# A change to a kernel

A Trainium2 kernel in raw Bass. Each change is traced through the code before it is run; then its result is given, and at the end why.

## The inputs

The reference program's inputs, by name, type and shape:

~~~text
x: float32 [12500, 32]
src: int32 [400000]
dst: int32 [400000]
edge_attr_4: float32 [400000, 4]
edge_attr_8: float32 [400000, 8]
L0_gnn_W1: float32 [8, 64]
L0_gnn_b1: float32 [64]
L0_gnn_W2: float32 [64, 64]
L0_gnn_b2: float32 [64]
L0_gnn_W3: float32 [64, 256]
L0_gnn_b3: float32 [256]
L0_gnn_Ws: float32 [8, 8]
L0_gnn_Wv: float32 [8, 8]
L1_gnn_attn_w: float32 [64]
~~~

## The kernel

This version passes the check below. Parts that the changes do not touch are left out, as marked.

~~~python
from contextlib import ExitStack
import concourse.bass as bass
from concourse import mybir
ALU = mybir.AluOpType
ACT = mybir.ActivationFunctionType
AX = mybir.AxisListType.X
F32 = mybir.dt.float32
I32 = mybir.dt.int32
P = 128
N, D = 12500, 32
E = 400000
T = E // P
MUL, NB, HR = 8, 8, 64
NTP = 4 * MUL * MUL
GT = 6
GC = GT * P
HC = GC // 2
SLOTS = 4
HALF = SLOTS // 2
ITERS = T // (GT * SLOTS)
CT = SLOTS * GT
PIECE = 8
LAST = ITERS * SLOTS
LAST_T = ITERS * CT
REST = T - LAST_T
# ... lines 26 to 28 left out
NJ = 98
NPAD = P * NJ
LASTJ = N - (P - 1) * NJ
FIRSTS = 800
ROW = E // FIRSTS
SEARCHES = 101
assert 0 < LASTJ <= NJ and NJ + 2 <= SEARCHES < ITERS and SEARCHES % 2 == 1
TW = D + 1
SW = D + 2
BT = 25
BLOCKS = T // BT
PAIRS = BLOCKS // 2
assert BLOCKS == 2 * PAIRS + 1
NBATCH = 7
BJ = NJ // NBATCH
SJ = 512 // D
PT = 2
GT1 = BT - PT
PC = PT * P
BC = BJ * TW
ROUND = 12582912.0
assert NBATCH * BJ == NJ and BC <= 512 and PT <= 3
TPAD = (ITERS + 1) * SLOTS * GT
# ... lines 52 to 57 stand in the diff
EPS = 1e-5
def build(nc, x, x_wide, x_t, src, src_pe, src_rows, dst, dst_firsts, dst_edges, sh, radial_t, w1, b1, w2, b2, w3, b3, w_self,
          attn, base, nodes, out):
    dst_v = dst.rearrange("(p t) -> p t", p=P)
    dst_rows = dst.rearrange("(r c) -> r c", c=ROW)
    scan0 = nc.dram_tensor("scan0", (E, D), F32, kind="Internal").ap()
    scan1 = nc.dram_tensor("scan1", (E, SW), F32, kind="Internal").ap()
    table = nc.dram_tensor("table", (NPAD, TW), F32, kind="Internal").ap()
    qrows = nc.dram_tensor("qrows", (BLOCKS + 2, PC), F32, kind="Internal").ap()
    starts = nc.dram_tensor("starts", (E, 1), F32, kind="Internal").ap()
    scan0_v = scan0.rearrange("(p t) d -> p t d", p=P)
# ... lines 69 to 76 stand in the diff
        def pb(name, shape):
            return ctx.enter_context(nc.psum_tensor(name, shape, F32))
        def sem(name):
            return ctx.enter_context(nc.semaphore(name))
        w1s = sb("w1s", [2 * NB, P])
        b1s = sb("b1s", [P, 1])
        w2s = sb("w2s", [P, P])
# ... lines 84 to 87 left out
        bases = sb("bases", [P, 1 + BJ + NBATCH + 1])
        iota = bases[:, 1:1 + BJ]
        near_bias = bases[:, 1 + BJ:1 + BJ + NBATCH]
        one = bases[:, 1 + BJ + NBATCH:]
        ident = sb("ident", [P, P])
        big = sb("big", [P, TPAD * 4])
        sh_v = big[:, :].rearrange("p (c k t) -> p c k t", k=4, t=CT)
        xts = big[0:D, 0:NPAD].rearrange("d (j p) -> d j p", j=NJ)
        pen = big[:, 0:T]
        fill = big[:, T:2 * T]
# ... lines 98 to 104 stand in the diff
        hid2 = early[:, SLOTS * HC:2 * SLOTS * HC].rearrange("p (b c) -> p b c", b=2)
        rows = early[:, 2 * SLOTS * HC:2 * SLOTS * HC + SLOTS * GT * XW].rearrange("p (k t c) -> p k t c", k=SLOTS, t=GT)
        near = [early[:, i * PC:(i + 1) * PC] for i in range(2)]
        qb = [early[:, (2 + i) * PC:(3 + i) * PC] for i in range(2)]
        hot = [early[:, 4 * PC + i * NBATCH * PC:4 * PC + (i + 1) * NBATCH * PC].rearrange("p (g e) -> p g e", g=NBATCH)
               for i in range(2)]
        hid1 = sb("hid1", [P, HC])
        hv = sb("hv", [P, 2, HALF * GT, 3 * MUL])
        bprod = sb("bprod", [P, HALF * GT, 3, MUL])
        PA = GT * MUL * 3 * MUL
        prod_f = sb("prod", [P, 2 * 2 * PA])
        prod_a = [prod_f[:, 2 * i * PA:(2 * i + 1) * PA] for i in range(2)]
        prod_b = [prod_f[:, (2 * i + 1) * PA:(2 * i + 2) * PA] for i in range(2)]
        red = sb("red", [P, NC, MUL, CT])
        tmp = sb("tmp", [P, 3, MUL, CT])
        msgs_f = sb("msgs", [P, 120 * D])
        sums_f = sb("sums", [P, 120 * D])
        keep8 = sb("keep8", [P, 2, PIECE * CT])
        def msgs(m, tiles):
# ... lines 124 to 136 stand in the diff
        junk = sb("junk", [P, FIRSTS])
        nodes_s = sb("nodes_s", [P, SEARCHES + 1])
        firsts_less = sb("firsts_less", [P, SEARCHES + 1])
        junk_row = sb("junk_row", [P, ROW])
        half_firsts = sb("half_firsts", [P, 1])
        row_i = sb("row_i", [P, 1], I32)
        dst_row = sb("dst_row", [P, ROW], I32)
        rows_all = [sb(f"rows_all{i}", [P, NJ + 1]) for i in range(2)]
        cnt_all = sb("cnt_all", [P, SEARCHES])
        upto = [sb(f"upto{i}", [P, NJ + 1]) for i in range(2)]
        end_f = sb("end_f", [P, NJ])
        end_i = sb("end_i", [P, NJ], I32)
        start_i = sb("start_i", [P, NJ], I32)
        deg = sb("deg", [P, NJ])
        has = sb("has", [P, NJ])
        has_w = sb("has_w", [P, NJ])
        firsts_r = sb("firsts_r", [TW, P], I32)
        lasts_r = sb("lasts_r", [TW, P], I32)
        cont_r = sb("cont_r", [TW, P])
        chain_r = sb("chain_r", [TW, P])
        contpen_r = sb("contpen_r", [TW, P])
        chainpen_r = sb("chainpen_r", [TW, P])
        fcount = sb("fcount", [P, 1])
        first_i = sb("first_i", [P, 1], I32)
        cr = [sb(f"cr{i}", [TW, P]) for i in range(6)]
        carry = sb("carry", [P, 2, TW])
        ends = sb("ends", [P, 2, TW])
        edge_row = sb("edge_row", [P, SW])
        edge_new = sb("edge_new", [P, SW])
        pm = sb("pm", [P, 4])
        agg0 = msgs_f[:, 0:NJ * D].rearrange("p (j w) -> p j w", j=NJ)
        agg1 = msgs_f[:, 0:NJ * SW].rearrange("p (j w) -> p j w", j=NJ)
# ... lines 169 to 175 stand in the diff
        score = sb("score", [P, 2, BT])
        diff = sb("diff", [P, 2, BT])
        got_f = [msgs_f[:, i * TW * BT:(i + 1) * TW * BT] for i in range(2)]
        got = [a.rearrange("p (f t) -> p f t", t=BT) for a in got_f]
        decay_f = msgs_f[:, 2 * TW * BT:3 * TW * BT]
        decay = decay_f.rearrange("p (f t) -> p f t", t=BT)
        enter1 = sb("enter1", [P, 1])
        run_at, run_size = 2 * BT * TW, 2 * (BT + 1) * SW
        run = prod_f[:, run_at:run_at + run_size].rearrange("p (k t w) -> p k t w", k=2, w=SW)
        picked_at = run_at + run_size
        picked = [prod_f[:, picked_at + i * BC:picked_at + (i + 1) * BC].rearrange("p (a w) -> p a w", a=BJ)
                  for i in range(2)]
        hid = pb("hid", [P, 2, 512])
        tpw = [pb(f"tpw{i}", [P, 3 * 512]) for i in range(2)]
        def tpw_v(b):
            return tpw[b][:, 0:GT * NTP].rearrange("p (t c) -> p t c", t=GT)
        acc_f = [tpw[i][:, 0:TW * BT] for i in range(2)]
        acc = [a.rearrange("p (f t) -> p f t", t=BT) for a in acc_f]
# ... lines 194 to 200 stand in the diff
        idx_in = [sem(f"idx_in{i}") for i in range(2)]
        rad_in = [sem(f"rad_in{i}") for i in range(2)]
        rows_in = [sem(f"rows_in{i}") for i in range(2)]
        layers_done, hid_ready = sem("layers_done"), sem("hid_ready")
        tpw_ready, tpw_used = sem("tpw_ready"), sem("tpw_used")
        hv_ready, bprod_ready, b_ready = sem("hv_ready"), sem("bprod_ready"), sem("b_ready")
        red_ready, scaled, msgs_ready = sem("red_ready"), sem("scaled"), sem("msgs_ready")
        sums_ready, sums_stored = sem("sums_ready"), [sem(f"sums_stored{i}") for i in range(2)]
        entered = sem("entered")
        keep_ready, keep8_ready, scanned = sem("keep_ready"), sem("keep8_ready"), sem("scanned")
        firsts_counted, row_ready, dst_row_in = sem("firsts_counted"), sem("row_ready"), sem("dst_row_in")
        row_counted = sem("row_counted")
        vec_step, masks_ready, nodes_ready = sem("vec_step"), sem("masks_ready"), sem("nodes_ready")
        to_pe, from_pe, to_act, from_act = sem("to_pe"), sem("from_pe"), sem("to_act"), sem("from_act")
        x_t_in, self_ready = sem("x_t_in"), sem("self_ready")
        edge_row_in, edge_row_out = sem("edge_row_in"), sem("edge_row_out")
        edge_new_ready = sem("edge_new_ready")
        batch_in = [[sem(f"batch{l}_in{i}") for i in range(NBATCH)] for l in range(2)]
        h1_ready, table_out, starts_out = sem("h1_ready"), sem("table_out"), sem("starts_out")
        fill_in, out_ready, out_stored = sem("fill_in"), sem("out_ready"), sem("out_stored")
        idx1_in = [sem(f"idx1_in{i}") for i in range(2)]
        ring_in = [sem(f"ring_in{i}") for i in range(2)]
        ring_used, block_step, exp_ready, row0_ready = sem("ring_used"), sem("block_step"), sem("exp_ready"), sem("row0_ready")
        pe_edges_in, qrows_ready, qrows_out = sem("pe_edges_in"), sem("qrows_ready"), sem("qrows_out")
        qb_in = [sem(f"qb_in{i}") for i in range(2)]
        near_ready, hot_ready = sem("near_ready"), sem("hot_ready")
        found_ready, found_used = sem("found_ready"), sem("found_used")
        mask_ready, picked_ready = sem("mask_ready"), sem("picked_ready")
        run_ready, run_stored = sem("run_ready"), [sem(f"run_stored{i}") for i in range(2)]
        decay_ready = sem("decay_ready")
        added, scanned1 = sem("added"), sem("scanned1")
        block = ctx.enter_context(nc.Block())
        @block.sync
        def _(sp):
# ... lines 235 to 242 stand in the diff
                sp.dma_start(b1s[units, :], b1).then_inc(weights_in, 16)
                sp.dma_start(b2s[units, :], b2).then_inc(weights_in, 16)
            sp.wait_ge(blocks_cleared, 2)
            for half in range(2):
# ... lines 247 to 270 stand in the diff
                    at = it * (SLOTS * HC) + (SLOTS + h * HALF) * HC
                    sp.wait_ge(rows_in[h], it * (16 * GT * HALF) + 16 * GT * HALF)
                    sp.dma_start(idx[:, h * HALF:(h + 1) * HALF, :],
                                 src[:, bass.ds(nxt, HALF * GT)]).then_inc(idx_in[h], 16)
                    sp.wait_ge(layers_done, it * SLOTS + (h + 1) * HALF)
                    sp.dma_start(rad[:, h * HALF:(h + 1) * HALF, :],
                                 radial_t[:, bass.ds(at, HALF * HC)]).then_inc(rad_in[h], 16)
            def store_sums(it, m):
                sp.wait_ge(sums_ready, it + 1)
                sp.dma_start(scan0_v[:, bass.ds(it * CT, CT), :], sums[m]).then_inc(sums_stored[m], 16)
            sp.wait_ge(qrows_ready, 1)
            sp.dma_start(qrows, row_q).then_inc(qrows_out, 16)
# ... lines 283 to 293 left out
            sp.dma_start(scan0_v[:, LAST_T:T, :], sums[0][:, 0:REST, :]).then_inc(sums_stored[0], 16)
            for h in range(2):
                sp.wait_ge(rad_in[h], 16 * (ITERS + 1))
            sp.wait_ge(qrows_out, 16)
            for b in range(NBATCH):
                sp.wait_ge(h1_ready, b + 1)
                if b == 0:
                    for k in range(2):
                        sp.dma_start(qb[k], qrows[k:k + 1, :].to_broadcast([P, PC])).then_inc(qb_in[k], 16)
                sp.dma_start(table_v[:, b * BJ:(b + 1) * BJ, :],
                             h1[0:P, b * BJ:(b + 1) * BJ, :]).then_inc(table_out, 16)
            sp.wait_ge(starts_out, 16 * NJ)
            sp.wait_ge(self_ready, -(-NJ // SJ))
            sp.dma_start(fill, starts_v).then_inc(fill_in, 16)
            def next_block(b, pair, k):
                sp.wait_ge(near_ready, b * NBATCH + NBATCH)
                sp.dma_start(qb[k], qrows[bass.ds(b + 2, 1), :].to_broadcast([P, PC])).then_inc(qb_in[k], 16)
                sp.wait_ge(ring_in[k], pair * (16 * GT1) + 16 * GT1)
                sp.dma_start(idx1[:, k, :], src[:, bass.ds(b * BT + 2 * BT, BT)]).then_inc(idx1_in[k], 16)
            def store_block(b, k):
                sp.wait_ge(run_ready, b + 1)
                sp.dma_start(scan1_v[:, bass.ds(b * BT, BT), :], run[:, k, 1:BT + 1, :])\
                  .then_inc(run_stored[k], 16)
            with sp.Fori(0, PAIRS) as pair:
                for k in range(2):
                    next_block(pair * 2 + k, pair, k)
                    store_block(pair * 2 + k, k)
# ... lines 321 to 332 stand in the diff
            for k in range(2):
                sp.wait_ge(qb_in[k], 16 * (PAIRS + 1))
        @block.gpsimd
        def _(pool):
            def gather(dest, source, index):
                return pool.indirect_dma_start(out=dest, out_offset=None, in_=source,
# ... lines 339 to 356 left out
            def gather_block(b, pair, k):
                pool.wait_ge(ring_used, b + 1)
                pool.wait_ge(found_ready, b * PT + 2 * PT)
                pool.wait_ge(idx1_in[k], pair * 16 + 16)
                pool.nop(nofuse=True)
                for t in range(GT1):
                    gather(ring[:, k, t, :], table[:, :], idx1[:, k, t:t + 1]).then_inc(ring_in[k], 16)
# ... lines 364 to 368 left out
            def gather_nodes(agg, scan, layer):
                for j in range(NJ):
                    gather(agg[:, j, :], scan[:, :], end_i[:, j:j + 1])\
                        .then_inc(batch_in[layer][j // BJ], 16)
# ... lines 373 to 387 left out
            pool.affine_select(out=ident[:, :], in_=ident[:, :], compare_op=ALU.not_equal, fill=1.0,
                               base=0, pattern=[[-1, P]], channel_multiplier=1).then_inc(ident_ready, 1)
# ... lines 390 to 396 left out
            for j in range(NJ):
                if j % BJ == 0:
                    pool.wait_ge(h1_ready, j // BJ + 1)
# ... lines 400 to 404 left out
            gather_block(BLOCKS - 1, PAIRS, 0)
# ... lines 406 to 410 left out
        def _(pe):
# ... lines 412 to 416 left out
                pe.wait_ge(hid_ready, g + 1)
                pe.matmul(hid[:, 1, 0:HC], w2s[:, :], hid1[:, :], start=True, stop=True)
                layer1((it + 1) if k == SLOTS - 1 else it, (k + 1) % SLOTS)
            def layer3(g, b):
                pe.wait_ge(tpw_used, g + 1)
                for t in range(GT):
# ... lines 423 to 433 stand in the diff
                    layer3(g, k % 2)
                    layers(g + 2, it + 1 if k + 2 >= SLOTS else it, (k + 2) % SLOTS)
            layer3(LAST, 0)
            turns = [0]
            def turn(out_ap, in_ap, size):
                turns[0] += 1
# ... lines 440 to 445 left out
            pe.wait_ge(x_in, 16 * 3)
            pe.wait_ge(tpw_used, LAST + 3)
            for j in range(NJ):
# ... lines 449 to 452 left out
                if at == SJ - 1 or j == NJ - 1:
                    mm.then_inc(self_ready, 1)
            def find_rows(b, k):
                pe.wait_ge(hot_ready, b * NBATCH + NBATCH + 2)
                for i in range(PT):
                    pe.wait_ge(found_used, b * PT + i + 1)
                    for g in range(NBATCH):
                        mm = pe.matmul(found[i][:, 0:BC], hot[k][:, g, i * P:(i + 1) * P],
                                       h1[:, g * BJ:(g + 1) * BJ, :].rearrange("p j w -> p (j w)"),
# ... lines 462 to 465 left out
            turn(hid[0:1, 1, 0:P], filled[:, T - 1:T], P)
# ... lines 467 to 470 left out
            turn(hid[0:TW, 1, 0:P], ends[:, 0, :], P)
            turn(hid[0:TW, 1, P:2 * P], ends[:, 1, :], P)
            turn(hid[:, 1, 0:TW], cr[5][:, :], TW)
            turn(hid[:, 1, P:P + TW], cr[4][:, :], TW)
        @block.scalar
        def _(act):
# ... lines 477 to 490 left out
            def count_firsts(it):
                act.activation(junk[:, :], firsts[:, :], ACT.Sign, bias=nodes_s[:, bass.ds(it + 1, 1)], scale=-1.0,
                               accum_out=firsts_less[:, bass.ds(it + 1, 1)]).then_inc(firsts_counted, 1)
            def choose_row(it):
                act.wait_ge(firsts_counted, it + 1)
                act.nop(nofuse=True)
                act.activation(row_i[:, :], firsts_less[:, bass.ds(it, 1)], ACT.Relu, bias=half_firsts[:, :],
                               scale=0.5).then_inc(row_ready, 1)
            def count_row(it):
                act.wait_ge(dst_row_in, it * 16 + 16)
                act.nop(nofuse=True)
# ... lines 502 to 515 stand in the diff
                               ACT.Copy).then_inc(keep8_ready, 1)
            def collect(it, m, before, tiles):
                act.wait_ge(scanned, it + 2)
                act.wait_ge(sums_stored[m], before * 16 + 16)
                act.activation(sums[m][:, 0:tiles, :], msgs(m, tiles).rearrange("p d t -> p t d"), ACT.Copy)\
                   .then_inc(sums_ready, 1)
            def iteration(it, m, before, searching, ahead=HALF):
                for k in range(SLOTS):
                    g = it * SLOTS + k
                    hidden(g + 2, k % 2)
                    if k % HALF == HALF - 1:
# ... lines 527 to 544 stand in the diff
                iteration(pair * 2 + 2, 0, pair, True)
            with act.Fori(SEARCHES // 2, ITERS // 2 - 1) as pair:
                iteration(pair * 2 + 1, 1, pair, False)
                iteration(pair * 2 + 2, 0, pair, False)
            iteration(ITERS - 1, 1, ITERS // 2 - 1, False, 1)
            collect(ITERS - 1, 1, ITERS // 2 - 1, CT)
            spread_keep(ITERS, 0, REST)
# ... lines 552 to 559 left out
            def exponents(b, k):
# ... lines 561 to 563 left out
                act.activation(decay[:, :, 1:], diff[:, 0, 1:].unsqueeze(1).to_broadcast([P, TW, BT - 1]), ACT.Exp)\
                   .then_inc(decay_ready, 1)
            def rows_out(b, k):
                act.wait_ge(scanned1, b + 1)
                act.activation(run[:, k, 1:, 0:TW], got[k].rearrange("p f t -> p t f"), ACT.Copy)\
                   .then_inc(run_ready, 1)
            def one_hot(b, pair, k):
                act.wait_ge(qb_in[k], pair * 16 + 16)
                act.wait_ge(found_ready, b * PT + PT)
# ... lines 573 to 590 left out
            exponents(BLOCKS - 1, 0)
            rows_out(BLOCKS - 1, 0)
# ... lines 593 to 598 left out
        def _(dve):
            done = [0]
            def link(ins):
                done[0] += 1
                ins.then_inc(vec_step, 1)
                dve.wait_ge(vec_step, done[0])
            asked = {"pe": 0, "act": 0}
            def turned(n=1):
                asked["pe"] += n
                dve.wait_ge(from_pe, asked["pe"])
            def applied(n=1):
                asked["act"] += n
                dve.wait_ge(from_act, asked["act"])
# ... lines 612 to 622 stand in the diff
                dve.sem_inc(sums_stored[m], 16)
            dve.sem_inc(ring_used, 2)
            dve.sem_inc(found_used, PT)
            dve.sem_inc(found_ready, 2 * PT)
            dve.sem_inc(hot_ready, 2)
            for k in range(2):
                dve.sem_inc(run_stored[k], 16)
            def slot(integers, quotient, temporary):
                link(dve.tensor_copy(quotient, integers))
                link(dve.tensor_scalar(temporary, quotient, 1.0 / BJ, -(BJ - 1) / (2.0 * BJ), ALU.mult, ALU.add))
                link(dve.tensor_scalar(temporary, temporary, ROUND, None, ALU.add))
                return dve.tensor_scalar(temporary, temporary, -ROUND, None, ALU.add)
# ... lines 635 to 653 stand in the diff
                dve.wait_ge(hv_ready, n + 1)
                dve.tensor_tensor(
                    bprod[:, 0:tiles, :, :], hv[:, h, 0:tiles, :].rearrange("p t (i u) -> p t i u", i=3),
                    sh1.rearrange("p o i t -> p (o t) i").unsqueeze(3).to_broadcast([P, tiles, 3, MUL]),
                    ALU.mult).then_inc(bprod_ready, 1)
            def bsum_end(n, h, count=HALF):
                slots, tiles = slice(h * HALF, h * HALF + count), count * GT
# ... lines 661 to 664 left out
            def products(g, k, b, n):
# ... lines 666 to 669 left out
                dve.tensor_tensor(
                    prod_a[b].rearrange("p (t w u) -> p t w u", t=GT, w=MUL),
                    w[:, :, 0:3 * MUL * MUL].rearrange("p t (w u) -> p t w u", w=MUL),
                    rows[:, k, :, 0:3 * MUL].unsqueeze(2).to_broadcast([P, GT, MUL, 3 * MUL]), ALU.mult)
                tiles = slice(k % HALF * GT, (k % HALF + 1) * GT)
                dve.tensor_tensor(
                    prod_b[b].rearrange("p (t i w u) -> p t i w u", t=GT, i=3, w=MUL),
                    w[:, :, 3 * MUL * MUL:].rearrange("p t (w u) -> p t w u", w=MUL).unsqueeze(2)
                    .to_broadcast([P, GT, 3, MUL, MUL]),
                    hv[:, k // HALF, tiles, :].rearrange("p t (i u) -> p t i u", i=3).unsqueeze(3)
                    .to_broadcast([P, GT, 3, MUL, MUL]),
# ... lines 681 to 688 left out
            def messages(it, m, tiles):
                sh_c = sh_v[:, bass.ds(it, 1), :, 0:tiles].rearrange("p o k t -> p (o k) t")
                sh0 = sh_c[:, 0:1, :].to_broadcast([P, MUL, tiles])
                dve.wait_ge(red_ready, it + 1)
                for i in range(3):
                    dve.tensor_tensor(tmp[:, i, :, 0:tiles], red[:, 1, :, 0:tiles],
                                      sh_c[:, 1 + i:2 + i, :].to_broadcast([P, MUL, tiles]), ALU.mult)
# ... lines 696 to 704 left out
            def carry_in(it, m, tiles):
# ... lines 706 to 708 left out
                dve.scalar_tensor_tensor(out=first, in0=msgs(1 - m, CT)[:, :, CT - 1],
                                         scalar=enter[:, bass.ds(it, 1)], in1=first,
                                         op0=ALU.mult, op1=ALU.add).then_inc(entered, 1)
            def scan(it, m, part, tiles):
                piece = msgs_f[:, m * CT * D + part * PIECE * tiles:m * CT * D + (part + 1) * PIECE * tiles]
                if part == 0:
                    dve.wait_ge(entered, it + 1)
                    dve.wait_ge(keep8_ready, it + 1)
                ins = dve.tensor_tensor_scan(piece, keep8[:, m, 0:PIECE * tiles], piece, 0.0, ALU.mult, ALU.add)
                if (part + 1) * PIECE == D:
                    ins.then_inc(scanned, 1)
            def groups(it, m, behind, ahead=HALF):
                for k in range(SLOTS):
# ... lines 722 to 727 stand in the diff
                        carry_in(behind, 1 - m, CT)
                    red_k = reduce(g, k)
                    if k % HALF == HALF - 1:
                        bsum_end(it * 2 + h + 1, 1 - h, ahead if h else HALF)
                    if behind is not None:
                        scan(behind, 1 - m, k, CT)
                    if k == SLOTS - 1:
# ... lines 735 to 744 stand in the diff
            groups(ITERS - 1, 1, ITERS - 2, 1)
            products(LAST, 0, 0, 2 * ITERS)
            carry_in(ITERS - 1, 1, CT)
            for part in range(D // PIECE):
                scan(ITERS - 1, 1, part, CT)
            reduce(LAST, 0).then_inc(red_ready, 1)
            dve.wait_ge(sums_ready, ITERS - 1)
# ... lines 752 to 758 left out
            link(dve.tensor_copy(keep[:, 0:T:CT], enter[:, :]))
            dve.sem_inc(to_pe, 1)
            link(dve.memset(cont_r[:, 0:1], 0.0))
            link(dve.tensor_tensor(cont_r[:, 1:P], firsts_r[:, 1:P], lasts_r[:, 0:P - 1], ALU.is_equal))
            link(dve.tensor_tensor(chain_r[:, :], firsts_r[:, :], lasts_r[:, :], ALU.is_equal))
# ... lines 764 to 766 left out
            link(dve.tensor_scalar(msgs_f[:, 0:T], dstf[:, :], dstf[:, 0:1], 0.0, ALU.is_equal, ALU.add,
                                   accum_out=fcount[:, :]))
            dve.scalar_tensor_tensor(out=first_i[:, :], in0=fcount[:, :], scalar=-1.0, in1=bases[:, 0:1],
                                     op0=ALU.add, op1=ALU.add).then_inc(masks_ready, 1)
            def carry_sums(width):
# ... lines 772 to 775 left out
                link(dve.memset(cr[2][0:width, 0:1], 0.0))
                link(dve.tensor_tensor(cr[2][0:width, 1:P], cr[1][0:width, 0:P - 1],
                                       cont_r[0:width, 1:P], ALU.mult))
                dve.sem_inc(to_pe, 1)
                turned()
            carry_sums(D)
            dve.wait_ge(edge_row_in, 16)
# ... lines 783 to 788 stand in the diff
            link(dve.tensor_scalar(rows_all[1][:, :], rows_all[0][:, :], 0.0, None, ALU.max))
            link(dve.scalar_tensor_tensor(out=upto[1][:, :], in0=rows_all[1][:, :], scalar=float(ROW),
                                          in1=upto[0][:, :], op0=ALU.mult, op1=ALU.add))
            link(dve.tensor_scalar(end_i[:, :], upto[1][:, 1:], -1.0, 0.0, ALU.add, ALU.max))
            dve.sem_inc(nodes_ready, 1)
            link(dve.tensor_tensor(deg[:, :], upto[1][:, 1:], upto[1][:, 0:NJ], ALU.subtract))
            link(dve.tensor_scalar(has[:, :], deg[:, :], 1.0, None, ALU.min))
            link(dve.tensor_scalar(has_w[:, :], has[:, :], 1.0 / 16.0, None, ALU.mult))
            link(dve.tensor_scalar(end_f[:, :], has[:, :], -float(ABSENT), float(ABSENT), ALU.mult, ALU.add))
            link(dve.tensor_tensor(start_i[:, :], upto[1][:, 0:NJ], end_f[:, :], ALU.add))
            link(dve.memset(tval[:, :], 0.0))
            dve.wait_ge(x_in, 16 * 3)
            for n in range(-(-NJ // SJ)):
                dve.wait_ge(self_ready, n + 1)
                cols = min(SJ, NJ - n * SJ)
                bank_ap = hid[:, 0, :] if n == 6 else bank(n)
                part = xs[:, n * SJ:n * SJ + cols, :]
                last = dve.scalar_tensor_tensor(out=part, in0=bank_ap[:, 0:cols * D].rearrange("p (j d) -> p j d", d=D),
# ... lines 807 to 809 left out
            link(dve.tensor_scalar(pen, keep[:, :], BIG, -BIG, ALU.mult, ALU.add))
            def bc(a):
                return a.unsqueeze(2).to_broadcast([P, BJ, D])
            vv = [a[0:P, :, :] for a in v]
            qq = [a[0:P, :] for a in q]
            def layernorm(dest):
                link(dve.tensor_reduce(qq[0], vv[1], AX, ALU.add))
                link(dve.tensor_scalar(qq[1], qq[0], 1.0 / D, None, ALU.mult))
                link(dve.tensor_tensor(vv[0], vv[1], bc(qq[1]), ALU.subtract))
                link(dve.tensor_tensor(vv[2], vv[0], vv[0], ALU.mult))
                link(dve.tensor_reduce(qq[0], vv[2], AX, ALU.add))
                link(dve.tensor_scalar(qq[2], qq[0], 1.0 / D, EPS, ALU.mult, ALU.add))
                dve.sem_inc(to_act, 1)
                applied()
                link(dve.reciprocal(qq[4], qq[3]))
                return dve.tensor_tensor(dest, vv[0], bc(qq[4]), ALU.mult)
            for b in range(NBATCH):
                js = slice(b * BJ, (b + 1) * BJ)
                dve.wait_ge(batch_in[0][b], 16 * BJ)
                link(dve.tensor_tensor(vv[0], agg0[0:P, js, :], bc(has_w[0:P, js]), ALU.mult))
                link(dve.tensor_tensor(vv[1], vv[0], xs[0:P, js, :], ALU.add))
                link(layernorm(h1[0:P, js, 0:D]))
                for a, dest in ((0, h1[0:P, js, D:TW].rearrange("p j o -> p (j o)")), (1, tval[0:P, js])):
                    link(dve.tensor_tensor(
                        vv[2], h1[0:P, js, 0:D],
                        attns[0:P, a * D:(a + 1) * D].unsqueeze(1).to_broadcast([P, BJ, D]), ALU.mult))
                    link(dve.tensor_reduce(dest, vv[2], AX, ALU.add))
                dve.sem_inc(h1_ready, 1)
            dve.wait_ge(fill_in, 16)
            link(dve.tensor_tensor_scan(filled, keep[:, :], fill, 0.0, ALU.mult, ALU.add))
            dve.sem_inc(to_pe, 1)
            carry_sums(1)
            link(dve.tensor_copy(carry[:, 0, 0:1], hid[:, 1, 0:1]))
            link(dve.tensor_scalar(spare, dstf[:, :], dstf[:, 0:1], carry[:, 0, 0:1], ALU.is_equal, ALU.mult))
            link(dve.tensor_tensor(filled, filled, spare, ALU.add))
            link(dve.memset(msgs_f[:, 0:3 * TW * BT], 0.0))
            link(dve.memset(run[:, 0, 0, SW - 1:SW], -BIG))
            dve.sem_inc(row0_ready, 1)
            def pick(b, k):
                edges = bass.ds(b * PT, PT)
                dve.tensor_tensor(mask[:, k, :, :], amod[:, edges].unsqueeze(2).to_broadcast([P, PT, BJ]),
                                  iota.unsqueeze(1).to_broadcast([P, PT, BJ]), ALU.is_equal).then_inc(mask_ready, 1)
                dve.wait_ge(mask_ready, b + 1)
                def keep_one(i):
                    dve.wait_ge(found_ready, b * PT + 2 * PT + i + 1)
                    if i > 1:
                        dve.wait_ge(picked_ready, b * PT + i - 1)
                    dve.tensor_tensor(picked[i % 2], found[i][:, 0:BC].rearrange("p (a w) -> p a w", a=BJ),
                                      mask[:, k, i, :].unsqueeze(2).to_broadcast([P, BJ, TW]), ALU.mult).then_inc(found_used, 1)
                keep_one(0)
                for i in range(PT):
                    if i + 1 < PT:
                        keep_one(i + 1)
                    dve.wait_ge(found_used, b * PT + PT + i + 1)
                    dve.tensor_reduce(ring[:, k, GT1 + i, :], picked[i % 2].rearrange("p a w -> p w a"), AX, ALU.add).then_inc(picked_ready, 1)
            def softmax_block(b, pair, k):
                n = b * BLOCK_STEPS
                edges = bass.ds(b * BT, BT)
                top = run[:, k, :, SW - 1]
                dve.wait_ge(ring_in[k], pair * (16 * GT1) + 16 * GT1)
                dve.wait_ge(picked_ready, b * PT + PT)
# ... lines 871 to 882 left out
                dve.tensor_tensor(diff[:, 0, :], top[:, 0:BT], pen[:, edges], ALU.add)\
# ... lines 884 to 890 left out
                for f in range(0, D, MUL):
                    ins = dve.tensor_tensor(acc[k][:, f:f + MUL, :].rearrange("p f t -> p t f"),
                                            acc[k][:, D, :].unsqueeze(2).to_broadcast([P, BT, MUL]),
                                            ring[:, k, :, f:f + MUL], ALU.mult)
                ins.then_inc(ring_used, 1)
                dve.tensor_copy(run[:, 1 - k, 0, SW - 1:SW], run[:, k, BT, SW - 1:SW]).then_inc(row0_ready, 1)
# ... lines 897 to 899 left out
                dve.scalar_tensor_tensor(out=first, in0=got[1 - k][:, :, BT - 1], scalar=enter1[:, :], in1=first,
                                         op0=ALU.mult, op1=ALU.add).then_inc(added, 1)
                dve.wait_ge(added, b + 1)
                for f in range(0, TW, PART):
                    part = slice(f * BT, min(f + PART, TW) * BT)
# ... lines 905 to 911 left out
            pick(BLOCKS - 1, 0)
            softmax_block(BLOCKS - 1, PAIRS, 0)
            dve.wait_ge(row0_ready, BLOCKS + 1)
            dve.wait_ge(scanned1, BLOCKS)
            dve.wait_ge(run_ready, BLOCKS)
            dve.tensor_copy(ends[:, 0, :], got[0][:, :, BT - 1])
            link(dve.tensor_copy(ends[:, 1, :], run[:, 1, 0, SW - 1:SW].to_broadcast([P, TW])))
            dve.sem_inc(to_pe, 2)
            turned(2)
            val, mx, cum, old, new, tot = (a[:, :] for a in cr)
            link(dve.tensor_copy(mx, hid[0:TW, 1, P:2 * P]))
            link(dve.tensor_copy(val, hid[0:TW, 1, 0:P]))
# ... lines 924 to 928 left out
            dve.sem_inc(to_act, 2)
# ... lines 930 to 936 left out
            dve.sem_inc(to_pe, 2)
            turned(2)
            link(dve.tensor_copy(carry[:, 0, :], hid[:, 1, 0:TW]))
            link(dve.tensor_copy(carry[:, 1, :], hid[:, 1, P:P + TW]))
# ... lines 941 to 945 left out
            dve.sem_inc(to_act, 1)
            applied()
            link(dve.tensor_scalar(edge_new[:, 0:TW], edge_row[:, 0:TW], pm[:, 1:2], None, ALU.mult))
            dve.tensor_copy(edge_new[:, SW - 1:SW], pm[:, 0:1])
            dve.scalar_tensor_tensor(out=edge_new[:, 0:TW], in0=carry[:, 0, :], scalar=pm[:, 2:3],
                                     in1=edge_new[:, 0:TW], op0=ALU.mult, op1=ALU.add)\
               .then_inc(edge_new_ready, 1)
            for b in range(NBATCH):
                js = slice(b * BJ, (b + 1) * BJ)
                dve.wait_ge(batch_in[1][b], 16 * BJ)
                link(dve.reciprocal(qq[4], agg1[0:P, js, D:TW].rearrange("p j o -> p (j o)")))
# ... lines 957 to 963 stand in the diff
    import concourse.bacc as bacc
    from concourse.bass_utils import run_bass_kernel_spmd
    get = {k: np.asarray(a) for k, a in inputs.items()}
    def features(a):
        return np.concatenate([a[..., 0:MUL]] + [a[..., MUL + i::3] for i in range(3)], axis=-1)
    x, src, dst = features(get["x"]), get["src"], get["dst"]
    src_t = np.zeros((P, SPAD), src.dtype)
    src_t[:, 0:T] = src.reshape(P, T)
    radial = np.zeros((NB, TPAD, P), get["edge_attr_8"].dtype)
    radial[:, 0:T, :] = get["edge_attr_8"].reshape(P, T, NB).transpose(2, 1, 0)
    radial_t = radial.reshape(NB, TPAD // GT, GT // 2, 2, P).transpose(3, 0, 1, 2, 4)
    sh = np.zeros((P, TPAD, 4), get["edge_attr_4"].dtype)
    sh[:, 0:T, :] = get["edge_attr_4"].reshape(P, T, 4)
    x_wide = np.concatenate([np.zeros_like(x[:, 0:MUL]), x[:, 0:MUL], x], axis=1)
    edge_tiles = src.reshape(P, BLOCKS, BT)[:, :, GT1:]
    src_rows = np.zeros((BLOCKS + 2, PT, P), src.dtype)
    src_rows[0:BLOCKS] = edge_tiles.transpose(1, 2, 0)
    x_pad = np.zeros((NPAD, D), x.dtype)
    x_pad[0:N] = x
# ... lines 983 to 992 left out
    base = np.zeros((P, 1 + BJ + NBATCH + 1), np.float32)
    base[:, 0] = [p * T for p in range(P)]
    base[:, 1:1 + BJ] = range(BJ)
    base[:, 1 + BJ:1 + BJ + NBATCH] = [[-(p * NBATCH + g) for g in range(NBATCH)] for p in range(P)]
    base[:, -1] = 1.0
    nodes = np.array([[p * NJ - 0.5 + j for j in range(-1, SEARCHES)] for p in range(P)], np.float32)
    edges = dst.reshape(P, T)
    arrays = dict(
        x=x_pad, x_wide=x_wide, x_t=x_pad.reshape(P, NJ, D).transpose(2, 1, 0), src=src_t,
        src_pe=edge_tiles.reshape(P, BLOCKS * PT), src_rows=src_rows.reshape(BLOCKS + 2, PT * P), dst=dst,
        dst_firsts=dst.reshape(FIRSTS, ROW)[:, 0].reshape(1, FIRSTS),
        dst_edges=np.stack([edges[:, 0], edges[:, T - 1]]),
        sh=sh.reshape(P, TPAD // CT, CT, 4).transpose(0, 1, 3, 2).reshape(P, 4 * TPAD), radial_t=radial_t.reshape(2 * NB, TPAD // GT * HC),
# ... lines 1006 to 1008 left out
        attn=features(get["L1_gnn_attn_w"].reshape(2, D)).reshape(1, 2 * D), base=base, nodes=nodes)
# ... lines 1010 to 1013 left out
    args.append(nc.dram_tensor("out_nodes", (N, D), F32, kind="ExternalOutput").ap())
    build(nc, *args)
    r = run_bass_kernel_spmd(nc, [arrays], core_ids=[0])
    nodes = r.results[0]["out_nodes"]
    return np.concatenate([nodes[:, 0:MUL], nodes[:, MUL:].reshape(N, 3, MUL).transpose(0, 2, 1).reshape(N, 3 * MUL)],
                          axis=1)
~~~

## The check

Each version is built for the chip and then run in the instruction-level simulator with its race detector on. The run must end, and the outputs must be finite and agree with the reference within bounds. A version can fail by a data race, a semaphore race, a deadlock, NaN or inf, wrong values, a read of memory that it has not written, or a refusal by the build. The simulator fills memory that was never written with NaN and refuses most reads of bytes that still belong to an earlier tile.

## Change 1, to the kernel above

~~~diff
--- before.py
+++ after.py
@@ -52,6 +52,7 @@
 SPAD = max(TPAD, (BLOCKS + 1) * BT)
 assert NPAD <= 4 * TPAD
 ABSENT = 1 << 20
+OPENING = 8 * 4 * CT
 BLOCK_STEPS = 6
 PART = 6
 BIG = 1.0e30
@@ -69,8 +70,8 @@
     scan1_v = scan1.rearrange("(p t) d -> p t d", p=P)
     starts_v = starts.rearrange("(p t) o -> p (t o)", p=P)
     table_v = table.rearrange("(p j) w -> p j w", p=P)
-    out_v = out[0:(P - 1) * NJ, :].rearrange("(p j) d -> p j d", p=P - 1)
-    out_last = out[(P - 1) * NJ:N, :].rearrange("(p j) d -> p j d", p=1)
+    out_v = out[0:(P - 1) * NJ, :].rearrange("(p j) d -> p (j d)", p=P - 1)
+    out_last = out[(P - 1) * NJ:N, :].rearrange("(p j) d -> p (j d)", p=1)
     with ExitStack() as ctx:
         def sb(name, shape, dt=F32):
             return ctx.enter_context(nc.sbuf_tensor(name, shape, dt))
@@ -98,7 +99,8 @@
         filled = big[:, 2 * T:3 * T]
         dstf = sb("dstf", [P, T])
         keep = sb("keep", [P, T])
-        xs = sb("xs", [P, NJ, D])
+        xs_f = sb("xs", [P, NJ * D])
+        xs = xs_f[:, :].rearrange("p (j d) -> p j d", d=D)
         idx = sb("idx", [P, SLOTS, GT], I32)
         early = sb("early", [P, max(2 * SLOTS * HC + SLOTS * GT * XW, (4 + 2 * NBATCH) * PC)])
         rad = early[0:2 * NB, 0:SLOTS * HC].rearrange("p (k c) -> p k c", k=SLOTS)
@@ -124,13 +126,15 @@
             return msgs_f[:, m * CT * D:m * CT * D + tiles * D].rearrange("p (d t) -> p d t", t=tiles)
         sums = [sums_f[:, i * CT * D:(i + 1) * CT * D].rearrange("p (t d) -> p t d", d=D) for i in range(2)]
         state = sb("state", [P, D])
+        v_f = sb("v_f", [P, max(3 * BJ * D, 2 * BLOCKS * PT + 3 * PC)])
+        v = [v_f[:, i * BJ * D:(i + 1) * BJ * D].rearrange("p (j d) -> p j d", d=D) for i in range(3)]
         amod = sb("amod", [P, BLOCKS * PT])
-        rounded = prod_f[:, 0:BLOCKS * PT]
-        src_pe_i = prod_f[:, BLOCKS * PT:2 * BLOCKS * PT]
+        rounded = v_f[:, 0:BLOCKS * PT]
+        src_pe_i = v_f[:, BLOCKS * PT:2 * BLOCKS * PT]
         row_at = 2 * BLOCKS * PT
-        row_i32 = prod_f[0:BLOCKS + 2, row_at:row_at + PC]
-        row_q = prod_f[0:BLOCKS + 2, row_at + PC:row_at + 2 * PC]
-        rounded_row = prod_f[0:BLOCKS + 2, row_at + 2 * PC:row_at + 3 * PC]
+        row_i32 = v_f[0:BLOCKS + 2, row_at:row_at + PC]
+        row_q = v_f[0:BLOCKS + 2, row_at + PC:row_at + 2 * PC]
+        rounded_row = v_f[0:BLOCKS + 2, row_at + 2 * PC:row_at + 3 * PC]
         mask = sb("mask", [P, 2, PT, BJ])
         enter = sb("enter", [P, ITERS + 1])
         firsts = sb("firsts", [P, FIRSTS], I32)
@@ -169,7 +173,6 @@
         spare = msgs_f[:, 0:T]
         h1 = sums_f[:, 0:NJ * TW].rearrange("p (j w) -> p j w", j=NJ)
         tval = sb("tval", [P, NJ])
-        v = [sb(f"v{i}", [P, BJ, D]) for i in range(3)]
         q = [sb(f"q{i}", [P, BJ]) for i in range(6)]
         idx1 = sb("idx1", [P, 2, BT], I32)
         ring = prod_f[:, 0:2 * BT * TW].rearrange("p (k t w) -> p k t w", k=2, w=TW)
@@ -194,7 +197,8 @@
         def bank(i):
             return tpw[i // 3][:, (i % 3) * 512:(i % 3 + 1) * 512]
         found = [bank(2), bank(5), hid[:, 0, :]]
-        weights_in, w3_in, edges_in, x_in = sem("weights_in"), sem("w3_in"), sem("edges_in"), sem("x_in")
+        weights_in, w3_in, dst_in, x_in = sem("weights_in"), sem("w3_in"), sem("dst_in"), sem("x_in")
+        base_in, sh_in, firsts_in = sem("base_in"), sem("sh_in"), sem("firsts_in")
         cleared, w3_scaled, starts_zeroed = sem("cleared"), sem("w3_scaled"), sem("starts_zeroed")
         blocks_cleared = sem("blocks_cleared")
         ident_base, ident_ready = sem("ident_base"), sem("ident_ready")
@@ -235,8 +239,6 @@
             for h in range(2):
                 sp.dma_start(idx[:, h * HALF:(h + 1) * HALF, :],
                              src[:, h * HALF * GT:(h + 1) * HALF * GT]).then_inc(idx_in[h], 16)
-            for k in range(2):
-                sp.dma_start(idx1[:, k, :], src[:, k * BT:(k + 1) * BT]).then_inc(idx1_in[k], 16)
             sp.dma_start(rad[:, 0:HALF, :], radial_t[:, 0:HALF * HC]).then_inc(rad_in[0], 16)
             for half in range(2):
                 units = slice(half * HR, (half + 1) * HR)
@@ -247,24 +249,27 @@
                 units = slice(half * HR, (half + 1) * HR)
                 sp.dma_start(w1s[half * NB:(half + 1) * NB, units], w1).then_inc(weights_in, 16)
                 sp.dma_start(w2s[units, units], w2).then_inc(weights_in, 16)
-            sp.dma_start(bases[:, :], base).then_inc(weights_in, 16)
-            sp.dma_start(nodes_s[:, :], nodes).then_inc(weights_in, 16)
-            sp.dma_start(firsts[:, :], dst_firsts.to_broadcast([P, FIRSTS])).then_inc(weights_in, 16)
-            sp.dma_start(src_pe_i.bitcast(I32), src_pe).then_inc(pe_edges_in, 16)
-            sp.dma_start(row_i32.bitcast(I32), src_rows).then_inc(pe_edges_in, 16)
             sp.wait_ge(cleared, 1)
             sp.dma_start(w3s[0:HR, :], w3).then_inc(w3_in, 16)
             sp.dma_start(w3s[HR:HR + 1, :], b3).then_inc(w3_in, 16)
-            sp.wait_ge(cleared, 2)
-            sp.dma_start(big[:, :], sh).then_inc(edges_in, 16)
-            sp.dma_start(sums_f[:, 0:T].bitcast(I32), dst_v).then_inc(edges_in, 16)
             sp.dma_start(rad[:, HALF:SLOTS, :], radial_t[:, HALF * HC:SLOTS * HC]).then_inc(rad_in[1], 16)
+            sp.dma_start(big[:, 0:OPENING], sh[:, 0:OPENING]).then_inc(sh_in, 16)
+            sp.dma_start(src_pe_i.bitcast(I32), src_pe).then_inc(pe_edges_in, 16)
+            sp.dma_start(row_i32.bitcast(I32), src_rows).then_inc(pe_edges_in, 16)
+            sp.dma_start(sums_f[:, 0:T].bitcast(I32), dst_v).then_inc(dst_in, 16)
+            sp.dma_start(nodes_s[:, :], nodes).then_inc(base_in, 16)
+            sp.dma_start(bases[:, :], base).then_inc(base_in, 16)
+            sp.dma_start(firsts[:, :], dst_firsts.to_broadcast([P, FIRSTS])).then_inc(firsts_in, 16)
+            sp.dma_start(big[:, OPENING:], sh[:, OPENING:]).then_inc(sh_in, 16)
+            sp.wait_ge(cleared, 3)
             sp.dma_start(starts_v, msgs_f[:, 0:T]).then_inc(starts_zeroed, 16)
-            sp.dma_start(firsts_r[:, :], dst_edges[0:1, :].to_broadcast([TW, P])).then_inc(edges_in, 16)
-            sp.dma_start(lasts_r[:, :], dst_edges[1:2, :].to_broadcast([TW, P])).then_inc(edges_in, 16)
+            sp.dma_start(firsts_r[:, :], dst_edges[0:1, :].to_broadcast([TW, P])).then_inc(dst_in, 16)
+            sp.dma_start(lasts_r[:, :], dst_edges[1:2, :].to_broadcast([TW, P])).then_inc(dst_in, 16)
             sp.dma_start(wselfs[:, :], w_self).then_inc(x_in, 16)
             sp.dma_start(attns[:, :], attn.to_broadcast([P, 2 * D])).then_inc(x_in, 16)
             sp.dma_start(xs[0:P, :, :], x.rearrange("(p j) d -> p j d", p=P)).then_inc(x_in, 16)
+            for k in range(2):
+                sp.dma_start(idx1[:, k, :], src[:, k * BT:(k + 1) * BT]).then_inc(idx1_in[k], 16)
             def refill(it):
                 for h in range(2):
                     nxt = it * (SLOTS * GT) + (SLOTS + h * HALF) * GT
@@ -321,12 +326,12 @@
             store_block(BLOCKS - 1, 0)
             for b in range(NBATCH):
                 sp.wait_ge(out_ready, b + 1)
-                sp.dma_start(out_v[:, b * BJ:(b + 1) * BJ, :],
-                             h1[0:P - 1, b * BJ:(b + 1) * BJ, 0:D]).then_inc(out_stored, 16)
+                sp.dma_start(out_v[:, b * BJ * D:(b + 1) * BJ * D],
+                             xs_f[0:P - 1, b * BJ * D:(b + 1) * BJ * D]).then_inc(out_stored, 16)
                 cols = min(BJ, LASTJ - b * BJ)
                 if cols > 0:
-                    sp.dma_start(out_last[:, b * BJ:b * BJ + cols, :],
-                                 h1[P - 1:P, b * BJ:b * BJ + cols, 0:D]).then_inc(out_stored, 16)
+                    sp.dma_start(out_last[:, b * BJ * D:(b * BJ + cols) * D],
+                                 xs_f[P - 1:P, b * BJ * D:(b * BJ + cols) * D]).then_inc(out_stored, 16)
             sp.wait_ge(out_stored, 16 * (NBATCH + -(-LASTJ // BJ)))
             sp.wait_ge(idx_in[1], 16 * (ITERS + 1))
             sp.wait_ge(idx1_in[1], 16 * (PAIRS + 1))
@@ -423,11 +428,11 @@
                     at = t % 2 * HC + t // 2 * P
                     mm = pe.matmul(tpw_v(b)[:, t, :], hid2[:, b, at:at + P], w3s[:, :], start=True, stop=True)
                 mm.then_inc(tpw_ready, 1)
-            pe.wait_ge(weights_in, 16 * 11)
-            pe.wait_ge(w3_scaled, 1)
+            pe.wait_ge(weights_in, 16 * 8)
             layer1(0, 0)
             layers(0, 0, 0)
             layers(1, 0, 1)
+            pe.wait_ge(w3_scaled, 1)
             with pe.Fori(0, ITERS) as it:
                 for k in range(SLOTS):
                     g = it * SLOTS + k
@@ -502,14 +507,14 @@
                 act.activation(junk_row[:, :], dst_row[:, :], ACT.Sign, bias=nodes_s[:, bass.ds(it, 1)], scale=-1.0,
                                accum_out=cnt_all[:, bass.ds(it, 1)]).then_inc(row_counted, 1)
             def search(it, k):
-                if k == 0:
+                if k == 1:
                     count_firsts(it)
                 if k == 2:
                     count_row(it)
                 if k == 3:
                     choose_row(it + 1)
-            act.wait_ge(weights_in, 16 * 11)
-            act.wait_ge(cleared, 3)
+            act.wait_ge(weights_in, 16 * 8)
+            act.wait_ge(cleared, 2)
             def spread_keep(it, m, tiles):
                 act.activation(keep8[:, m, 0:PIECE * tiles].rearrange("p (f t) -> p f t", t=tiles),
                                keep[:, bass.ds(it * CT, tiles)].unsqueeze(1).to_broadcast([P, PIECE, tiles]),
@@ -527,18 +532,23 @@
                         h = k // HALF
                         spread_hv(it * 2 + h + 1, it + 1 if h else it, 1 - h, ahead if h else HALF)
                     if k == 1:
+                        if before is None:
+                            act.wait_ge(keep_ready, 1)
                         spread_keep(it, m, CT)
                     if searching:
+                        if k == 1 and before is None:
+                            act.wait_ge(base_in, 16 * 2)
+                            act.wait_ge(firsts_in, 16)
+                            act.wait_ge(qrows_out, 16)
                         search(it, k)
                     if k == SLOTS - 1 and before is not None:
                         collect(it - 1, 1 - m, before, CT)
+            choose_row(0)
             act.wait_ge(layers_done, 1)
             silu1().then_inc(hid_ready, 1)
             hidden(0, 0)
             hidden(1, 1)
             spread_hv(0, 0, 0)
-            act.wait_ge(keep_ready, 1)
-            choose_row(0)
             iteration(0, 0, None, True)
             with act.Fori(0, SEARCHES // 2) as pair:
                 iteration(pair * 2 + 1, 1, pair, True)
@@ -612,11 +622,11 @@
             dve.memset(w1s[:, :], 0.0).then_inc(blocks_cleared, 1)
             dve.memset(w2s[:, :], 0.0).then_inc(blocks_cleared, 1)
             dve.memset(w3s[:, :], 0.0).then_inc(cleared, 1)
-            dve.memset(msgs_f[:, :], 0.0).then_inc(cleared, 1)
             link(dve.memset(hid2[:, :, :], 0.0))
             dve.memset(hid2[HR:HR + 1, :, :], 1.0)
             dve.memset(half_firsts[:, :], FIRSTS / 2.0 - 1.0)
             dve.memset(firsts_less[:, 0:1], 0.0).then_inc(cleared, 1)
+            dve.memset(msgs_f[:, :], 0.0).then_inc(cleared, 1)
             dve.sem_inc(firsts_counted, 1)
             dve.sem_inc(tpw_used, 2)
             for m in range(2):
@@ -635,19 +645,20 @@
             dve.wait_ge(w3_in, 32)
             w110 = w3s[:, 0:3 * MUL * MUL].rearrange("p (w u) -> p w u", w=MUL)[:, :, 0:MUL]
             dve.tensor_scalar(w110, w110, 1.0 / 3.0 ** 0.5, None, ALU.mult).then_inc(w3_scaled, 1)
-            dve.wait_ge(edges_in, 16 * 4)
-            link(dve.tensor_copy(dstf[:, :], sums_f[:, 0:T].bitcast(I32)))
-            dve.memset(keep[:, 0:1], 0.0)
-            link(dve.tensor_tensor(keep[:, 1:T], dstf[:, 1:T], dstf[:, 0:T - 1], ALU.is_equal))
-            link(dve.tensor_copy(enter[:, :], keep[:, 0:T:CT]))
-            link(dve.memset(keep[:, 0:T:CT], 0.0))
-            dve.sem_inc(keep_ready, 1)
-            dve.wait_ge(starts_zeroed, 16)
             dve.wait_ge(pe_edges_in, 32)
             link(slot(src_pe_i.bitcast(I32), amod[:, :], rounded[:, :]))
             link(dve.scalar_tensor_tensor(out=amod[:, :], in0=rounded[:, :], scalar=-float(BJ), in1=amod[:, :],
                                           op0=ALU.mult, op1=ALU.add))
             slot(row_i32.bitcast(I32), rounded_row, row_q).then_inc(qrows_ready, 1)
+            def find_starts():
+                dve.wait_ge(dst_in, 16)
+                link(dve.tensor_copy(dstf[:, :], sums_f[:, 0:T].bitcast(I32)))
+                dve.memset(keep[:, 0:1], 0.0)
+                link(dve.tensor_tensor(keep[:, 1:T], dstf[:, 1:T], dstf[:, 0:T - 1], ALU.is_equal))
+                link(dve.tensor_copy(enter[:, :], keep[:, 0:T:CT]))
+                link(dve.memset(keep[:, 0:T:CT], 0.0))
+                dve.sem_inc(keep_ready, 1)
+                dve.wait_ge(starts_zeroed, 16)
             def bsum(n, it, h, count=HALF):
                 tiles = count * GT
                 sh1 = sh_v[:, bass.ds(it, 1), 1:4, h * HALF * GT:h * HALF * GT + tiles]
@@ -722,6 +733,8 @@
                     g = it * SLOTS + k
                     h = k // HALF
                     products(g, k, k % 2, it * 2 + h)
+                    if k == 0 and behind is None:
+                        find_starts()
                     if k % HALF == HALF - 1:
                         bsum(it * 2 + h + 1, it + 1 if h else it, 1 - h, ahead if h else HALF)
                     if k == 0 and behind is not None:
@@ -735,10 +748,12 @@
                         red_k.then_inc(red_ready, 1)
                         messages(it, m, CT)
             dve.sem_inc(scanned, 1)
+            dve.wait_ge(sh_in, 16)
             bsum(0, 0, 0)
             bsum_end(0, 0)
-            dve.wait_ge(qrows_out, 16)
             groups(0, 0, None)
+            dve.wait_ge(sh_in, 32)
+            dve.wait_ge(dst_in, 16 * 3)
             with dve.Fori(0, ITERS // 2 - 1) as pair:
                 groups(pair * 2 + 1, 1, pair * 2)
                 groups(pair * 2 + 2, 0, pair * 2 + 1)
@@ -783,6 +798,7 @@
             dve.tensor_tensor(edge_new[:, 0:D], edge_row[:, 0:D], hid[:, 1, 0:D], ALU.add)\
                .then_inc(edge_new_ready, 1)
             dve.wait_ge(row_counted, SEARCHES)
+            dve.wait_ge(base_in, 16 * 2)
             link(dve.tensor_scalar(upto[0][:, :], cnt_all[:, 1:NJ + 2], 0.5, ROW / 2.0, ALU.mult, ALU.add))
             link(dve.tensor_scalar(rows_all[0][:, :], firsts_less[:, 1:NJ + 2], 0.5, FIRSTS / 2.0 - 1.0,
                                    ALU.mult, ALU.add))
@@ -957,7 +973,7 @@
                 link(dve.tensor_tensor(qq[5], qq[4], has[0:P, js], ALU.mult))
                 link(dve.tensor_tensor(vv[0], agg1[0:P, js, 0:D], bc(qq[5]), ALU.mult))
                 link(dve.tensor_tensor(vv[1], vv[0], h1[0:P, js, 0:D], ALU.add))
-                layernorm(h1[0:P, js, 0:D]).then_inc(out_ready, 1)
+                layernorm(xs[0:P, js, :]).then_inc(out_ready, 1)
                 dve.wait_ge(out_ready, b + 1)
 def kernel(**inputs):
     import numpy as np
~~~

### Trace

1. The hunks in order.
 - `OPENING = 8 * 4 * CT` = 768 columns.
 - `out_v`/`out_last` become flat 2-D views.
 - `xs` becomes a view of `xs_f`.
 - `v_f` replaces the three `v` tiles and takes `rounded`, `src_pe_i`, `row_i32`, `row_q` and `rounded_row` from `prod_f`.
 - `edges_in` is replaced by `dst_in` and `sh_in`; `base_in` and `firsts_in` split off `weights_in`.
 - The sync opening is reordered: `big` is loaded in two DMAs, `idx1` is loaded last, and the `cleared` waits change.
 - The output leaves from `xs_f`.
 - PE waits for 8 weight loads, and for `w3_scaled` later.
 - `count_firsts` moves to k == 1. ACT waits `cleared` 2 and gains waits on `base_in`, `firsts_in` and `qrows_out`; `choose_row(0)` moves earlier.
 - DVE: the `msgs_f` memset goes last, `find_starts` moves into `groups(0, 0, None)`, new `sh_in`/`dst_in`/`base_in` waits appear, and the `qrows_out` wait goes.
 - The final layernorm writes `xs`.

2. Size of `v_f`. T = 3125, BLOCKS = 125, PT = 2, PC = 256. The packed use is 500 + 768 = 1268 columns and the three work tiles need 3*14*32 = 1344. The max is 1344, so both fit. Row views use 127 partitions. The views are disjoint: 0:250, 250:500, 500:756, 756:1012, 1012:1268.

3. Does `row_q` survive until its store has read it? DVE no longer waits `qrows_out`, but products write `prod_f`, which is no longer shared with `row_q`. `vv` is written only in the node phase. By then DVE has waited `sums_ready`, which ACT raises in `collect`, after ACT's own `act.wait_ge(qrows_out, 16)` at k == 1 of iteration 0. That closes it.

4. `weights_in`: b1 and b2 twice, w1 and w2 twice, 8 DMAs, and the waits ask 16*8. Both waits take the full total, so no partial count is involved.

5. `cleared` order is now w3s (1), firsts_less (2), msgs_f (3). Sync loads w3s after 1 and stores zeros from `msgs_f` after 3. ACT waits 2, which covers the hid2 and half_firsts memsets ahead of it on the in-order VectorE queue. `choose_row(0)` reads only `firsts_less[:, 0:1]` and `half_firsts`, and `firsts_counted` is 1 from DVE. It holds.

6. Count of firsts. For it = 0, `count_firsts(0)` at k == 1 follows the `base_in` 32 and `firsts_in` 16 waits, both full totals. `choose_row(1)` at k == 3 waits `firsts_counted` 2, which is 1 + 1. `count_row(0)` at k == 2 reads `nodes_s` after `base_in` too.

7. DVE's `first_i` reads `bases[:, 0:1]` before DVE's own `base_in` wait. DVE has by then waited `sums_ready`, raised after ACT's `base_in` wait, so the load is ordered before the read.

8. `sh_in`. Sync issues:
 `sp.dma_start(big[:, 0:OPENING], sh[:, 0:OPENING]).then_inc(sh_in, 16)`
 and, after src_pe, src_rows, dst, nodes, bases and firsts,
 `sp.dma_start(big[:, OPENING:], sh[:, OPENING:]).then_inc(sh_in, 16)`.
 No wait stands between the two. DVE waits `dve.wait_ge(sh_in, 16)`, then `bsum(0, 0, 0)` reads sh_v chunk 0, in the first 96 columns. Can the second DMA supply part of that 16? The Trainium skill's DMA page says each engine posts its own +1 when its share lands, that completion is not FIFO per issuing engine, and that two DMAs in flight on one semaphore can fill a count before the earlier has fully landed. With 128 partitions each DMA has 16 engine increments. Engine 3 may lag on the first DMA while engine 0 finishes both: 15 + 1 = 16 while eight partitions of the opening are absent. Each increment is strongly ordered after earlier writes of its own engine only, which does not help engine 3.
 So, looked at alone, this wait could be met by different increments, and the read of `big` would then be unordered against the first load.

9. Might something else delay the second `sh` DMA until the first has completed? The sync stream between them is only dma_start calls; the next wait is `sp.wait_ge(cleared, 3)`, which comes after it and tracks DVE memsets, not DMAs. No wait on sync closes the question.

10. `dst_in`. Sync issues the `sums_f[:, 0:T]` load with `dst_in`, later `firsts_r` and `lasts_r`, both also `dst_in`, 48 in all. `find_starts` waits `dve.wait_ge(dst_in, 16)` and copies `sums_f`. Between them stand `cleared` 3 and the issue of the `starts_v` store, not its completion. The `firsts_r` load has a destination of TW = 33 partitions, and the issuing sequencer posts any unused engines' share at once, so its increments can arrive before the 128-partition dst load is whole. DVE waits nothing else tied to the dst load before the copy. The second wait, `16 * 3`, comes after `groups(0, 0, None)`, too late for this copy. Before the change the single wait was `edges_in, 16 * 4`, the total. This is the same form a second time.

11. Order of events in `groups(0)`: `find_starts` follows `products(0, 0, 0, 0)`. It needs `starts_zeroed`, which needs `cleared` 3, already given. ACT reaches `keep_ready` at k == 1 after `hidden(2, 0)`; `find_starts` itself asks only for DMAs. ACT's `qrows_out` wait depends on `qrows_ready`, raised before `bsum(0, 0, 0)`. No cycle appears in the printed lines.

12. Opening extent: iteration 0 reads sh chunks 0 and 1, columns 0 to 191, inside 768. Loop trips come after `sh_in` 32, a full count.

13. PE now runs `layer1`/`layers` before `w3_scaled`; these use w1s and w2s. `layer3`, reading w3s, comes after the wait. In order.

14. Output: layernorm writes `xs[0:P, js, :]`, 14*32 = 448 columns; sync stores `xs_f` columns b*448 onward after `out_ready` b+1. The last layer-0 read of `xs` lies before on DVE. LASTJ = 54, giving 14, 14, 14, 12 columns of nodes and 4 stores, as `-(-54 // 14)` = 4. Shapes agree.

15. Weighing. Sizes, output, PE and ACT changes hold. Two waits are partial, `sh_in` at 16 of 32 and `dst_in` at 16 of 48, and the second is reachable by increments of DMAs in flight together. The first met is `sh_in` before `bsum(0, 0, 0)`. The underlying condition is an ambiguous wait rather than a missing one, so a semaphore race is the forecast; a data race on `big` or `sums_f` is its consequence and the second candidate.

Verdict before the run: it fails with a semaphore race (chance of passing: 6 in 100).

### Result

The version failed with a semaphore race.

~~~text
SemaphoreRace: DVE (I-2702) waits for semaphore $102 dst_in >= 16, which can be met by SP (I-71) (incremented it to 16) and also by SP (I-79) (incremented it to 48): on hardware the wait may pass after either.
~~~

## Trying a fix

Step 10 found this: DVE I-2702 is the dst_in >= 16 wait in find_starts, I-71 the sums_f load, I-79 the lasts_r load that reaches 48. Each early wait needs its own semaphore; `sh_in` in step 8 has the same form and is split too.

~~~diff
--- before.py
+++ after.py
@@ -200,4 +200,5 @@
         weights_in, w3_in, dst_in, x_in = sem("weights_in"), sem("w3_in"), sem("dst_in"), sem("x_in")
         base_in, sh_in, firsts_in = sem("base_in"), sem("sh_in"), sem("firsts_in")
+        sh_rest_in, edges_in = sem("sh_rest_in"), sem("edges_in")
         cleared, w3_scaled, starts_zeroed = sem("cleared"), sem("w3_scaled"), sem("starts_zeroed")
         blocks_cleared = sem("blocks_cleared")
@@ -261,9 +262,9 @@
             sp.dma_start(bases[:, :], base).then_inc(base_in, 16)
             sp.dma_start(firsts[:, :], dst_firsts.to_broadcast([P, FIRSTS])).then_inc(firsts_in, 16)
-            sp.dma_start(big[:, OPENING:], sh[:, OPENING:]).then_inc(sh_in, 16)
+            sp.dma_start(big[:, OPENING:], sh[:, OPENING:]).then_inc(sh_rest_in, 16)
             sp.wait_ge(cleared, 3)
             sp.dma_start(starts_v, msgs_f[:, 0:T]).then_inc(starts_zeroed, 16)
-            sp.dma_start(firsts_r[:, :], dst_edges[0:1, :].to_broadcast([TW, P])).then_inc(dst_in, 16)
-            sp.dma_start(lasts_r[:, :], dst_edges[1:2, :].to_broadcast([TW, P])).then_inc(dst_in, 16)
+            sp.dma_start(firsts_r[:, :], dst_edges[0:1, :].to_broadcast([TW, P])).then_inc(edges_in, 16)
+            sp.dma_start(lasts_r[:, :], dst_edges[1:2, :].to_broadcast([TW, P])).then_inc(edges_in, 16)
             sp.dma_start(wselfs[:, :], w_self).then_inc(x_in, 16)
             sp.dma_start(attns[:, :], attn.to_broadcast([P, 2 * D])).then_inc(x_in, 16)
@@ -753,6 +754,6 @@
             bsum_end(0, 0)
             groups(0, 0, None)
-            dve.wait_ge(sh_in, 32)
-            dve.wait_ge(dst_in, 16 * 3)
+            dve.wait_ge(sh_rest_in, 16)
+            dve.wait_ge(edges_in, 16 * 2)
             with dve.Fori(0, ITERS // 2 - 1) as pair:
                 groups(pair * 2 + 1, 1, pair * 2)
~~~

Every wait on dst_in, sh_in, sh_rest_in and edges_in now asks for the full total of its semaphore, so no other DMA can supply part of it. The loads keep their order, and the waits before the DVE loop still cover the rest of big, firsts_r and lasts_r. Two more semaphores are taken, which should fit. The remaining risk is a fault hidden behind the first message, for instance in left-out lines that use the moved buffers. Chance of passing: 84 in 100.

The patched version passed the check.

The run confirms that the printed program passes with the four semaphores waited at their totals; the patched version was not run on a chip. It cures the fault and gives up only two more semaphores: the early reads and the order of the loads stay. No message named `sh_in`, and no run tested its split alone. "Each early wait needs its own semaphore" is too strong: a sync wait for `dst_in` 16 before the `firsts_r` load would also order it.

## Why change 1 failed

The rule that decides: a wait for at least a count is safe against an increment it did not count if that increment is ordered after the wait, or after the increments that the wait did count. The `firsts_r` and `lasts_r` loads are ordered after neither. The Trainium skill's DMA page gives the basis: each engine posts its own +1, so two DMAs in flight on one semaphore can fill a count early. A chip could therefore copy `dst` rows that have not landed.

Before the change all four loads were on `edges_in`, and DVE waited for the total, `16 * 4`, before the copy.

The trace in hindsight. Step 10 decided it. Its "Between them stand `cleared` 3 and the issue of the `starts_v` store" is short: the `nodes_s`, `bases`, `firsts` and second `big` loads are issued there too, five DMAs in all, and sync waits for none of them before it issues the `firsts_r` load. Step 15's "The first met is `sh_in`" holds for the order of the waits on DVE, but the message names `dst_in`. Steps 8 and 9 describe the same form on `sh_in`, 16 of 32 with no wait between the two loads; no message confirms it, and the patched version no longer has it. Other recounts hold: 8 weight loads, 1344 columns, chunks of 96 columns, 4 last-row stores. The pass shows no deadlock, in line with step 11, though steps 11 and 13 partly rest on left-out lines.

To carry over. When a change splits one wait for a semaphore's total into an early wait for the first DMA and a later one for the rest, check whether the later DMAs are ordered after that early wait or after the completion of the first DMA; if after neither, and the waiting engine does not already know the first DMA complete, give them a semaphore of their own or hold their issue back until the first has landed.
